# A change to a kernel

A Trainium2 kernel in Tile. Each change is traced through the code before it is run; then its result is given, and at the end why.

## The reference

~~~python
import numpy as np
import jax
import jax.numpy as jnp
def _softmax(x, axis=-1):
    return jax.nn.softmax(x, axis=axis)
def _gelu(x):
    return jax.nn.gelu(x, approximate=True)
def _silu(x):
    return jax.nn.silu(x)
def _sigmoid(x):
    return jax.nn.sigmoid(x)
def _layernorm(x, axis=-1, eps=1e-5):
    m = jnp.mean(x, axis=axis, keepdims=True)
    v = jnp.var(x, axis=axis, keepdims=True)
    return (x - m) / jnp.sqrt(v + eps)
def _scatter_add(tgt, idx, src, axis=0):
    return tgt.at[idx].add(src)
def _segment_sum(src, seg, n):
    return jax.ops.segment_sum(src, seg, n)
kernel_name = 'mk_adj_preln_d2_adj_512_cae5a0'
def setup_inputs(seed: int = 0):
    np.random.seed(seed)
    _w = jnp.asarray
    def _rec_inputs():
        import jax
        import jax.numpy as jnp
        _gk = jax.random.key(seed)
        x = -0.0002928 + 1 * jax.random.normal(jax.random.fold_in(_gk, 1), (4096, 512), jnp.float32)
        _w = (1.0 + jnp.arange(4096, dtype=jnp.float32)) ** -0.5
        _w = _w / _w.mean()
        _pij = jnp.clip(0.000976562 * _w[:, None] * _w[None, :], 0.0, 1.0)
        _a = jax.random.uniform(jax.random.fold_in(_gk, 2), (4096, 4096)) < _pij
        _af = _a.astype(jnp.float32)
        adj = _af
        return x, adj
    x, adj = _rec_inputs()
    def _L0_gnn_setup():
        import jax, jax.numpy as jnp
        import numpy as np
        N = 8192
        D_IN = 512
        D_OUT = 512
        NEG_BIG = -9000000000000000.0
        key = jax.random.key(seed)
        kx, ka, kw, kb, kn, ke = jax.random.split(key, 6)
        x = jax.random.normal(kx, (N, D_IN), dtype=jnp.float32)
        adj = (jax.random.uniform(ka, (N, N)) > 0.9).astype(jnp.float32)
        stdv = 1.0 / np.sqrt(D_OUT)
        weight = jax.random.uniform(kw, (D_IN, D_OUT), minval=-stdv, maxval=stdv, dtype=jnp.float32)
        bias = jax.random.uniform(kb, (D_OUT,), minval=-stdv, maxval=stdv, dtype=jnp.float32)
        node_w = jax.random.uniform(kn, (D_IN, 1), minval=-1.0, maxval=1.0, dtype=jnp.float32)
        stdv_e = 1.0 / np.sqrt(D_IN)
        edge_w = jax.random.uniform(ke, (D_IN, D_IN), minval=-stdv_e, maxval=stdv_e, dtype=jnp.float32)
        return {'x': x, 'adj': adj, 'weight': weight, 'bias': bias, 'node_w': node_w, 'edge_w': edge_w}
    _L0_gnn_all = _L0_gnn_setup()
    _L0_gnn_in = {k: v for k, v in _L0_gnn_all.items() if k in ('weight', 'bias', 'node_w', 'edge_w', )}
    del _L0_gnn_all
    def _L1_gnn_setup():
        import jax, jax.numpy as jnp
        import numpy as np
        N, IN_DIM, H, D = (4096, 512, 8, 64)
        NEG = -1000000000.0
        key = jax.random.key(seed)
        k1, k2, k3, k4, k5, k6 = jax.random.split(key, 6)
        data = jax.random.normal(k1, (N, IN_DIM), dtype=jnp.float32)
        r = jax.random.uniform(k2, (N, N), dtype=jnp.float32)
        connectivity = jnp.where(r < 0.05, 0.0, NEG).astype(jnp.float32)
        lim_w = float(np.sqrt(6.0 / (IN_DIM + H * D)))
        W = jax.random.uniform(k3, (H * D, IN_DIM), jnp.float32, -lim_w, lim_w)
        b = jnp.zeros((H * D,), jnp.float32)
        lim_p = float(np.sqrt(6.0 / (H * D + 1)))
        src_proj = jax.random.uniform(k4, (1, H, D), jnp.float32, -lim_p, lim_p)
        trg_proj = jax.random.uniform(k5, (1, H, D), jnp.float32, -lim_p, lim_p)
        return {'data': data, 'connectivity': connectivity, 'W': W, 'b': b, 'src_proj': src_proj, 'trg_proj': trg_proj}
    _L1_gnn_all = _L1_gnn_setup()
    _L1_gnn_in = {k: v for k, v in _L1_gnn_all.items() if k in ('W', 'b', 'src_proj', 'trg_proj', )}
    del _L1_gnn_all
    return {
        "x": x,
        "adj": adj,
        "L0_gnn_weight": _L0_gnn_in["weight"],
        "L0_gnn_bias": _L0_gnn_in["bias"],
        "L0_gnn_node_w": _L0_gnn_in["node_w"],
        "L0_gnn_edge_w": _L0_gnn_in["edge_w"],
        "L1_gnn_W": _L1_gnn_in["W"],
        "L1_gnn_b": _L1_gnn_in["b"],
        "L1_gnn_src_proj": _L1_gnn_in["src_proj"],
        "L1_gnn_trg_proj": _L1_gnn_in["trg_proj"],
    }
def reference(x, adj, L0_gnn_weight, L0_gnn_bias, L0_gnn_node_w, L0_gnn_edge_w, L1_gnn_W, L1_gnn_b, L1_gnn_src_proj, L1_gnn_trg_proj):
    import jax
    import jax.numpy as jnp
    def _L0_gnn_ref(x, adj, weight, bias, node_w, edge_w):
        import jax, jax.numpy as jnp
        import numpy as np
        N = 8192
        D_IN = 512
        D_OUT = 512
        NEG_BIG = -9000000000000000.0
        node_att = jax.nn.softmax(x @ node_w, axis=0)
        h = x @ edge_w
        e = h @ h.T
        e = jnp.where(adj > 0, e, NEG_BIG)
        edge_att = jax.nn.softmax(e, axis=1)
        combined_att = node_att * edge_att
        support = x @ weight
        output = adj * combined_att @ support
        return output + bias
    def _L1_gnn_ref(data, connectivity, W, b, src_proj, trg_proj):
        import jax, jax.numpy as jnp
        import numpy as np
        N, IN_DIM, H, D = (4096, 512, 8, 64)
        NEG = -1000000000.0
        data1 = (data @ W.T + b).reshape(N, H, D)
        src = jnp.einsum('nhd,xhd->nh', data1, src_proj)
        trg = jnp.einsum('nhd,xhd->nh', data1, trg_proj)
        e = src.T[:, :, None] + trg.T[:, None, :]
        e = jnp.where(e >= 0, e, 0.01 * e)
        e = e + connectivity[None, :, :]
        scores = jax.nn.softmax(e, axis=-1)
        out = jnp.einsum('hnm,hmd->hnd', scores, data1.transpose(1, 0, 2))
        out = out.transpose(1, 0, 2).reshape(N, H * D)
        return out
    h = jnp.maximum(_layernorm(x, axis=-1), 0.0)
    x = x + _L0_gnn_ref(h, adj, L0_gnn_weight, L0_gnn_bias, L0_gnn_node_w, L0_gnn_edge_w)
    h = jnp.maximum(_layernorm(x, axis=-1), 0.0)
    x = x + _L1_gnn_ref(h, adj, L1_gnn_W, L1_gnn_b, L1_gnn_src_proj, L1_gnn_trg_proj)
    return x
~~~

## The kernel

This version passes the check below.

~~~python
from contextlib import ExitStack
import concourse.bass as bass
import concourse.tile as tile
from concourse import bass_isa, mybir
from concourse._compat import with_exitstack
from concourse.masks import make_identity
FP = mybir.dt.float32
AF = mybir.ActivationFunctionType
ALU = mybir.AluOpType
AX = mybir.AxisListType
PSUM = bass.MemoryType.PSUM
DRAM = bass.MemoryType.DRAM
P = 128
NEG_BIG = -9000000000000000.0
LOWEST = -3.0e38
EPS = 1e-5
SLOPE = 0.01
def row_bcast(ap, n, offset=0):
    return bass.AP(tensor=ap.tensor, offset=ap.offset + offset, ap=[[0, P], [1, n]])
@with_exitstack
def kernel_body(
    ctx: ExitStack,
    tc: tile.TileContext,
    x: bass.AP,
    adj: bass.AP,
    adj_t: bass.AP,
    weight: bass.AP,
    bias: bass.AP,
    node_w: bass.AP,
    edge_w: bass.AP,
    w1t: bass.AP,
    b1: bass.AP,
    src_proj: bass.AP,
    trg_proj: bass.AP,
    out: bass.AP,
):
    nc = tc.nc
    N, F = x.shape
    H, D = 8, 64
    HG, WL = 4, 1024
    WT = WL // P
    NT = N // P
    KC = F // P
    BL = 512
    NB = N // BL
    TB = BL // P
    const = ctx.enter_context(tc.tile_pool(name="const", bufs=1))
    dram = ctx.enter_context(tc.tile_pool(name="dram", bufs=1, space=DRAM))
    ident = const.tile([P, P], FP, name="ident")
    make_identity(nc, ident)
    eps = const.tile([P, 1], FP, name="eps")
    nc.vector.memset(eps, EPS)
    x1 = dram.tile([N, F], FP, name="x1")
    z_d = dram.tile([H * NT, P], FP, name="z_d")
    e_d = dram.tile([N, N], FP, name="e_d")
    mx_d = [dram.tile([TB, P], FP, name=f"mx_d{b}") for b in range(NB)]
    xb_d = dram.tile([N, F], FP, name="xb_d")
    big = ctx.enter_context(tc.tile_pool(name="l0", bufs=1))
    sup = big.tile([P, NT, F], FP, name="sup")
    na = big.tile([P, NT], FP, name="na")
    s_n = big.tile([P, H, NT], FP, name="s_n")
    t_m = big.tile([P, H, NT], FP, name="t_m")
    ones = big.tile([P, 1], FP, name="ones")
    nc.vector.memset(ones, 1.0)
    l0 = ExitStack()
    mid = l0.enter_context(tc.tile_pool(name="mid", bufs=1))
    rm = mid.tile([P, NT, NB], FP, name="rm")
    acc_z = mid.tile([P, BL], FP, name="acc_z")
    mb_0 = mid.tile([P, BL], FP, name="mb_0")
    first = ExitStack()
    hep = first.enter_context(tc.tile_pool(name="het", bufs=1))
    he_t = [hep.tile([P, KC, BL], FP, name=f"he_t{b}") for b in range(NB)]
    with tc.tile_pool(name="w0", bufs=1) as wp, tc.tile_pool(name="a0", bufs=2) as ap_, tc.tile_pool(
        name="a0s", bufs=8
    ) as sp, tc.tile_pool(name="a0p", bufs=2, space=PSUM) as pp, tc.manual_schedule():
        we = wp.tile([P, KC, F], FP, name="we")
        ws = wp.tile([P, KC, F], FP, name="ws")
        nw_b = wp.tile([P, F], FP, name="nw_b")
        nw = wp.tile([P, KC], FP, name="nw")
        bias_b = wp.tile([P, F], FP, name="bias_b")
        nc.sync.dma_start(nw, node_w)
        nc.scalar.dma_start(ws, weight.rearrange("(k p) f -> p k f", p=P))
        nc.scalar.dma_start(we, edge_w.rearrange("(k p) f -> p k f", p=P))
        nc.scalar.dma_start(bias_b, row_bcast(bias, F))
        pw = pp.tile([P, KC, P], FP, name="pt")
        for k in range(KC):
            nc.tensor.matmul(pw[:, k, :], nw[:, k:k + 1].to_broadcast([P, P]), ident, start=True, stop=True)
        nc.vector.tensor_copy(nw_b.rearrange("p (k q) -> p k q", k=KC), pw)
        lg = wp.tile([P, NT], FP, name="lg")
        xts, mvs, sds, hs, hts = {}, {}, {}, {}, {}
        def fetch(t):
            xts[t] = sp.tile([P, F], FP, name="xt")
            nc.sync.dma_start(xts[t], x[t * P:(t + 1) * P, :])
        def stats(t):
            st = sp.tile([P, 6], FP, name="st")
            nc.vector.bn_stats(st, xts[t])
            mvs[t] = sp.tile([P, 2], FP, name="mv")
            nc.vector.bn_aggr(mvs[t], st)
            sds[t] = sp.tile([P, 1], FP, name="sd")
            nc.scalar.activation(sds[t], mvs[t][:, 1:2], AF.Sqrt, bias=eps)
        def norm(t):
            rs = sp.tile([P, 1], FP, name="rs")
            nc.vector.reciprocal(rs, sds.pop(t))
            mr = sp.tile([P, 1], FP, name="mr")
            nc.vector.scalar_tensor_tensor(mr, mvs.pop(t)[:, 0:1], -1.0, rs, op0=ALU.mult, op1=ALU.mult)
            hs[t] = sp.tile([P, F], FP, name="h", bufs=5)
            nc.scalar.activation(hs[t], xts[t], AF.Relu, bias=mr, scale=rs)
        def turn(t):
            b, j = divmod(t, TB)
            if j == 0:
                hts[b] = ap_.tile([P, KC, BL], FP, name="h_t")
            h = hs.pop(t)
            pt = pp.tile([P, KC, P], FP, name="pt")
            for k in range(KC):
                nc.tensor.transpose(pt[:, k, :], h[:, k * P:(k + 1) * P], ident)
            hw = sp.tile([P, F], FP, name="hw", bufs=2)
            nc.vector.tensor_tensor_reduce(hw, h, nw_b, 1.0, 0.0, ALU.mult, ALU.add, lg[:, t:t + 1])
            nc.vector.tensor_copy(hts[b][:, :, j * P:(j + 1) * P], pt)
            xb = sp.tile([P, F], FP, name="xb", bufs=1)
            nc.gpsimd.tensor_tensor(xb, xts.pop(t), bias_b, ALU.add)
            nc.gpsimd.dma_start(xb_d[t * P:(t + 1) * P, :], xb)
        def support(t):
            b, j = divmod(t, TB)
            ps = pp.tile([P, F], FP, name="ps")
            for k in range(KC):
                nc.tensor.matmul(ps, hts[b][:, k, j * P:(j + 1) * P], ws[:, k, :],
                                 start=(k == 0), stop=(k == KC - 1))
            nc.vector.tensor_copy(sup[:, t, :], ps)
        def edges(b, d):
            pe = pp.tile([P, BL], FP, name="pe")
            for k in range(KC):
                nc.tensor.matmul(pe, we[:, k, d * P:(d + 1) * P], hts[b][:, k, :],
                                 start=(k == 0), stop=(k == KC - 1))
            nc.scalar.copy(he_t[b][:, d, :], pe)
        done = {fetch: 0, stats: 0, norm: 0}
        def upto(f, t):
            while done[f] < min(t + 1, NT):
                f(done[f])
                done[f] += 1
        def step(t):
            if t < NT:
                ahead = 0 if t < TB else 3
                for u in range(t, t + ahead + 1):
                    upto(fetch, u + 4)
                    upto(stats, u)
                    upto(norm, u)
                    upto(stats, u + 1)
                turn(t)
        for t in range(TB):
            step(t)
            if t > 0:
                support(t - 1)
        support(TB - 1)
        for b in range(NB):
            for j in range(TB):
                edges(b, j)
                step((b + 1) * TB + j)
            if b + 1 < NB:
                for j in range(TB):
                    support((b + 1) * TB + j)
        m1 = sp.tile([P, 1], FP, name="m1")
        nc.vector.tensor_reduce(m1, lg, AX.X, ALU.max)
        m2 = sp.tile([P, 1], FP, name="m2")
        nc.gpsimd.partition_all_reduce(m2, m1, P, bass_isa.ReduceOp.max)
        m3 = sp.tile([P, 1], FP, name="m3")
        nc.vector.tensor_scalar(m3, m2, -1.0, None, ALU.mult)
        s1 = sp.tile([P, 1], FP, name="s1")
        nc.scalar.activation(na, lg, AF.Exp, bias=m3, accum_out=s1)
        s2 = sp.tile([P, 1], FP, name="s2")
        nc.gpsimd.partition_all_reduce(s2, s1, P, bass_isa.ReduceOp.add)
        s3 = sp.tile([P, 1], FP, name="s3")
        nc.vector.reciprocal(s3, s2)
        nc.vector.tensor_scalar(na, na, s3, None, ALU.mult)
    def maxima(i, acc, psum, pool):
        mx = pool.tile([P, TB], FP, name="mx")
        nc.vector.tensor_reduce(mx, rm[:, i * TB:(i + 1) * TB, i:NB], AX.X, ALU.max)
        pc = psum.tile([P, TB, P], FP, name="pt")
        for j in range(TB):
            nc.tensor.transpose(pc[:, j, :], acc[:, j * P:(j + 1) * P], ident)
        cm = pool.tile([P, TB], FP, name="cm")
        nc.vector.tensor_reduce(cm, pc, AX.X, ALU.max)
        nc.vector.tensor_tensor(mx, mx, cm, ALU.max)
        yield
        pm = psum.tile([P, BL], FP, name="pt")
        nc.tensor.transpose(pm[:TB, 0:P], mx, ident)
        ms = pool.tile([TB, P], FP, name="ms")
        nc.vector.tensor_copy(ms, pm[:TB, 0:P])
        nc.gpsimd.dma_start(mx_d[i], ms)
    with tc.tile_pool(name="mx", bufs=1) as mxp, tc.tile_pool(name="b_a", bufs=6) as adjp, tc.tile_pool(
        name="b_e", bufs=4
    ) as esp, tc.tile_pool(name="b_m", bufs=2) as mkp, tc.tile_pool(name="b_s", bufs=2) as sp, tc.tile_pool(
        name="b_p", bufs=6, space=PSUM
    ) as p_e, tc.tile_pool(name="b_x", bufs=2, space=PSUM) as p_x, tc.manual_schedule():
        accs = [mxp.tile([P, BL], FP, name=f"acc{b}") for b in range(NB - 1)] + [acc_z]
        items = [(i, j, t) for i in range(NB) for j in range(i, NB) for t in range(i * TB, (i + 1) * TB)]
        loaded, masks = {}, {}
        def parts(i, j, t):
            w = (j + 1) * BL - t * P if j == i else BL
            return w, (j + 1) * BL - w, P if j == i else 0
        def load(i, j, t):
            w, lo, sk = parts(i, j, t)
            rows = slice(t * P, (t + 1) * P)
            ar = adjp.tile([P, BL], FP, name="ar")
            nc.sync.dma_start(ar[:, :w], adj[rows, lo:lo + w])
            ac = None
            if w > sk:
                ac = adjp.tile([P, BL], FP, name="ac")
                nc.sync.dma_start(ac[:, sk:w], adj_t[rows, lo + sk:lo + w])
            loaded[i, j, t] = ar, ac
        def mask(i, j, t):
            w, lo, sk = parts(i, j, t)
            ar, ac = loaded.pop((i, j, t))
            mk = mkp.tile([P, BL], FP, name="mk")
            nc.vector.tensor_scalar(mk[:, :w], ar[:, :w], 0.0, NEG_BIG, ALU.is_le, ALU.mult)
            mc = None
            if ac is not None:
                mc = mkp.tile([P, BL], FP, name="mc")
                nc.vector.tensor_scalar(mc[:, sk:w], ac[:, sk:w], 0.0, NEG_BIG, ALU.is_le, ALU.mult)
            masks[i, j, t] = mk, mc
        def scores(i, j, t):
            w, lo, sk = parts(i, j, t)
            mk, mc = masks.pop((i, j, t))
            pe = p_e.tile([P, BL], FP, name="pe")
            for k in range(KC):
                nc.tensor.matmul(pe[:, :w], he_t[i][:, k, (t % TB) * P:(t % TB + 1) * P], he_t[j][:, k, BL - w:],
                                 start=(k == 0), stop=(k == KC - 1))
            es = esp.tile([P, BL], FP, name="es")
            nc.scalar.copy(es[:, :w], pe[:, :w])
            nc.gpsimd.dma_start(e_d[t * P:(t + 1) * P, lo:lo + w], es[:, :w])
            nc.vector.tensor_tensor_reduce(mk[:, :w], pe[:, :w], mk[:, :w], 1.0, NEG_BIG, ALU.add, ALU.max,
                                           rm[:, t, j:j + 1])
            if mc is not None:
                acc = accs[j][:, BL - w + sk:]
                if t == 0:
                    nc.vector.tensor_tensor(acc, pe[:, sk:w], mc[:, sk:w], ALU.add)
                else:
                    nc.vector.tensor_tensor(mc[:, sk:w], pe[:, sk:w], mc[:, sk:w], ALU.add)
                    nc.vector.tensor_tensor(acc, acc, mc[:, sk:w], ALU.max)
        nc.vector.memset(accs[0][:, 0:P], LOWEST)
        ends = {}
        for n in range(-6, len(items)):
            for f, ahead in ((load, 6), (mask, 1), (scores, 0)):
                if 0 <= n + ahead < len(items):
                    f(*items[n + ahead])
            if n >= 0:
                i, j, t = items[n]
                if j == NB - 1 and t % TB == TB - 1 and i < NB - 1:
                    ends[n + 2] = ends[n + 3] = maxima(i, accs[i], p_x, sp)
                next(ends.get(n, iter(())), None)
                if (i, j) == (1, 1) and t % TB == TB - 1:
                    nc.sync.dma_start(mb_0, row_bcast(mx_d[0], BL))
    first.close()
    with tc.tile_pool(name="c_a", bufs=11) as adjp, tc.tile_pool(name="c_b", bufs=4) as ebp, tc.tile_pool(
        name="c_e", bufs=9
    ) as etp, tc.tile_pool(name="c_w", bufs=3) as wkp, tc.tile_pool(name="c_t", bufs=3) as atp, tc.tile_pool(
        name="c_m", bufs=2
    ) as mxp, tc.tile_pool(name="c_o", bufs=4) as iop, tc.tile_pool(name="c_s", bufs=2) as sp, tc.tile_pool(
        name="c_p", bufs=1, space=PSUM
    ) as p_o, tc.tile_pool(name="c_q", bufs=3, space=PSUM) as p_t, tc.tile_pool(
        name="c_r", bufs=1, space=PSUM
    ) as p_r, tc.manual_schedule():
        steps = [(b, m) for b in range(NB) for m in range(NT)]
        blk = {}
        src, aj, ex, at = {}, {}, {}, {}
        def rows_of(m):
            return slice(m * P, (m + 1) * P)
        def load(b, m):
            cols = slice(b * BL, (b + 1) * BL)
            if m == 0:
                mb = mxp.tile([P, BL], FP, name="mb") if b else mb_0
                if b:
                    nc.gpsimd.dma_start(mb, row_bcast(mx_d[b], BL))
                blk[b] = [mb, None, None, None]
            if m // TB == b:
                if m % TB == 0:
                    eb = ebp.tile([P, TB, BL], FP, name="eb")
                    for i in range(TB):
                        q = (m + i) * P
                        nc.sync.dma_start(eb[:, i, i * P:], e_d[q:q + P, q:(b + 1) * BL])
                        src[b, m + i] = eb
            elif m // TB < b:
                et = etp.tile([P, BL], FP, name="et")
                nc.sync.dma_start(et, e_d[rows_of(m), cols])
                src[b, m] = et
            elif m % TB == 0:
                eb = ebp.tile([P, TB, BL], FP, name="eb")
                nc.sync.dma_start(eb, e_d[cols, m * P:m * P + BL].rearrange("(j p) f -> p j f", p=P))
                for i in range(TB):
                    src[b, m + i] = eb
            a = adjp.tile([P, BL], FP, name="a")
            nc.sync.dma_start(a, adj_t[rows_of(m), cols])
            aj[b, m] = a
        def turn(b, m):
            i = m % TB
            n = TB if m // TB > b else i if m // TB == b else 0
            eb = src[b, m]
            parts = []
            if n > 0:
                pt = p_t.tile([P, BL], FP, name="pt")
                for j in range(n):
                    nc.tensor.transpose(pt[:, j * P:(j + 1) * P], eb[:, j, i * P:(i + 1) * P], ident)
                parts.append((slice(0, n * P), pt))
            if n < TB:
                parts.append((slice(n * P, BL), eb[:, i, :] if m // TB == b else eb))
            src[b, m] = parts
        def exps(b, m):
            mk = wkp.tile([P, BL], FP, name="mk")
            nc.vector.tensor_scalar(mk, aj[b, m], 0.0, NEG_BIG, ALU.is_le, ALU.mult)
            d = wkp.tile([P, BL], FP, name="d")
            for cs, part in src.pop((b, m)):
                nc.vector.tensor_tensor(d[:, cs], part[:, cs], blk[b][0][:, cs], ALU.subtract)
            nc.vector.tensor_tensor(d, d, mk, ALU.add)
            e = wkp.tile([P, BL], FP, name="ex")
            nc.scalar.activation(e, d, AF.Exp)
            ex[b, m] = e
        def weigh(b, m):
            e = ex[b, m]
            w = atp.tile([P, BL], FP, name="at")
            nc.vector.tensor_tensor(w, e, aj.pop((b, m)), ALU.mult)
            at[b, m] = w
            if m == 0:
                return
            if m == 1:
                racc = mxp.tile([P, BL], FP, name="racc")
                blk[b][1] = racc
                nc.gpsimd.tensor_tensor(racc, ex.pop((b, 0)), e, ALU.add)
            else:
                racc = blk[b][1]
                nc.gpsimd.tensor_tensor(racc, racc, e, ALU.add)
            del ex[b, m]
        def gather(b, m):
            if m == 0:
                blk[b][2] = [p_o.tile([P, F], FP, name=f"po{j}") for j in range(TB)]
                blk[b][3] = []
            if m == TB * 2:
                for j in range(TB):
                    xt = iop.tile([P, F], FP, name="xt")
                    nc.sync.dma_start(xt, xb_d[rows_of(b * TB + j), :])
                    blk[b][3].append(xt)
            mb, racc, po, xts = blk[b]
            last = m == NT - 1
            if last:
                rs = p_r.tile([P, TB], FP, name="rs")
                for j in range(TB):
                    nc.tensor.matmul(rs[:, j:j + 1], racc[:, j * P:(j + 1) * P], ones, start=True, stop=True)
            w = at.pop((b, m))
            for j in range(TB):
                nc.tensor.matmul(po[j], w[:, j * P:(j + 1) * P], sup[:, m, :], start=(m == 0), stop=last)
            if last:
                for j in range(TB):
                    oc = iop.tile([P, F], FP, name="oc")
                    if b < NB - 1:
                        nc.scalar.copy(oc, po[j])
                    left.append((b * TB + j, oc if b < NB - 1 else po[j], oc, rs if j == 0 else None, xts[j]))
        left, scale = [], {}
        def finish():
            t, acc, oc, rs, xt = left.pop(0)
            b, j = divmod(t, TB)
            if j == 0:
                sc = sp.tile([P, TB], FP, name="sc")
                nc.vector.reciprocal(sc, rs)
                nc.vector.tensor_tensor(sc, sc, na[:, b * TB:(b + 1) * TB], ALU.mult)
                scale[b] = sc
            nc.vector.scalar_tensor_tensor(oc, acc, scale[b][:, j:j + 1], xt, op0=ALU.mult, op1=ALU.add)
            nc.gpsimd.dma_start(x1[rows_of(t), :], oc)
        wt = {}
        xl, mvs, sds, hs, hts, vps = {}, {}, {}, {}, {}, {}
        def heads(ap):
            return ap.rearrange("p (h d) -> p h d", h=H)
        def w_fetch():
            wt["w1"] = ebp.tile([P, TB, BL], FP, name="eb")
            nc.scalar.dma_start(wt["w1"], w1t.rearrange("(k p) f -> p k f", p=P))
            for key, ap in (("b", b1), ("s", src_proj), ("t", trg_proj)):
                wt[key] = adjp.tile([P, BL], FP, name="a")
                nc.scalar.dma_start(wt[key], row_bcast(ap, F))
        def fetch(t):
            xl[t] = etp.tile([P, BL], FP, name="et")
            nc.sync.dma_start(xl[t], x1[rows_of(t), :])
        def stats(t):
            st = sp.tile([P, 6], FP, name="st", bufs=4)
            nc.vector.bn_stats(st, xl[t])
            mvs[t] = sp.tile([P, 2], FP, name="mv", bufs=6)
            nc.vector.bn_aggr(mvs[t], st)
            sds[t] = sp.tile([P, 1], FP, name="sd", bufs=6)
            nc.scalar.activation(sds[t], mvs[t][:, 1:2], AF.Sqrt, bias=eps)
        def norm(t):
            rs = sp.tile([P, 1], FP, name="ri", bufs=4)
            nc.vector.reciprocal(rs, sds.pop(t))
            mr = sp.tile([P, 1], FP, name="mr", bufs=4)
            nc.vector.scalar_tensor_tensor(mr, mvs.pop(t)[:, 0:1], -1.0, rs, op0=ALU.mult, op1=ALU.mult)
            hs[t] = atp.tile([P, BL], FP, name="at")
            nc.scalar.activation(hs[t], xl.pop(t), AF.Relu, bias=mr, scale=rs)
        def turn_h(t):
            h = hs.pop(t)
            pt = p_t.tile([P, BL], FP, name="pt")
            for k in range(KC):
                nc.tensor.transpose(pt[:, k * P:(k + 1) * P], h[:, k * P:(k + 1) * P], ident)
            hts[t] = wkp.tile([P, BL], FP, name="d")
            nc.scalar.copy(hts[t], pt)
        def linear(t):
            h_t = hts.pop(t)
            vps[t] = p_o.tile([P, F], FP, name=f"po{t % TB}")
            for k in range(KC):
                nc.tensor.matmul(vps[t], h_t[:, k * P:(k + 1) * P], wt["w1"][:, k, :],
                                 start=(k == 0), stop=(k == KC - 1))
        prs = {}
        def values(t):
            v = sup[:, t, :]
            nc.vector.tensor_tensor(v, vps.pop(t), wt["b"], ALU.add)
            for key, name in (("t", "ex"), ("s", "mk")):
                prs[t, key] = wkp.tile([P, BL], FP, name=name)
                eng = nc.vector if t == NT - 1 and key == "t" else nc.gpsimd
                eng.tensor_tensor(prs[t, key], v, wt[key], ALU.mult)
        def logits(t, keys="ts"):
            for key in keys:
                dst = {"t": t_m, "s": s_n}[key]
                nc.vector.tensor_reduce(dst[:, :, t], heads(prs.pop((t, key))), AX.X, ALU.add)
        tm1 = sp.tile([P, H], FP, name="tm1", bufs=1)
        tmx = sp.tile([H, 1], FP, name="tmx", bufs=1)
        tmb = big.tile([P, H], FP, name="tmb")
        s_d = dram.tile([HG, WT, P], FP, name="s_d")
        end = len(steps)
        def tail(s):
            if s == -6:
                w_fetch()
            if -6 <= s and s + 6 < NT:
                fetch(s + 6)
            if s == -2:
                stats(0)
                stats(1)
                norm(0)
                stats(2)
                norm(1)
            if s >= 0:
                if 0 < s:
                    values(s - 1)
                if s + 2 < NT:
                    norm(s + 2)
                if s + 3 < NT:
                    stats(s + 3)
                if s == 0:
                    turn_h(0)
                if s + 1 < NT:
                    turn_h(s + 1)
                linear(s)
                if s > 1:
                    logits(s - 2)
                if s == WT + 2:
                    pt = p_t.tile([P, BL], FP, name="pt")
                    for h in range(HG):
                        nc.tensor.transpose(pt[:WT, h * P:(h + 1) * P], s_n[:, h, 0:WT], ident)
                    st = sp.tile([WT, HG, P], FP, name="s_t", bufs=1)
                    nc.vector.tensor_copy(st.rearrange("t h p -> t (h p)"), pt[:WT, :])
                    nc.gpsimd.dma_start(s_d.rearrange("h t p -> t h p"), st)
        stages = ((load, 8), (turn, 3), (exps, 2), (weigh, 1), (gather, 0))
        for s in range(-8, end):
            for f, ahead in stages:
                if 0 <= s + ahead < end:
                    f(*steps[s + ahead])
                if f is weigh:
                    if left and s % NT > 1:
                        finish()
                    tail(s - end)
                    if s == 3:
                        ending = maxima(NB - 1, acc_z, p_t, sp)
                    if s in (3, 4):
                        next(ending, None)
        while left:
            finish()
        for s in range(NT):
            tail(s)
        logits(NT - 2, "t")
        nc.vector.tensor_reduce(tm1, t_m[:, :, 0:NT - 1], AX.X, ALU.max)
        values(NT - 1)
        logits(NT - 1, "t")
        nc.vector.tensor_tensor(tm1, tm1, t_m[:, :, NT - 1], ALU.max)
        pt = p_t.tile([P, BL], FP, name="pt")
        nc.tensor.transpose(pt[:H, 0:P], tm1, ident)
        logits(NT - 2, "s")
        nc.vector.tensor_reduce(tmx, pt[:H, 0:P], AX.X, ALU.max)
        logits(NT - 1, "s")
        pb = p_t.tile([P, BL], FP, name="pt")
        nc.tensor.matmul(pb[:, 0:H], tmx.to_broadcast([H, P]), ident[:H, :H], start=True, stop=True)
        nc.vector.tensor_copy(tmb, pb[:, 0:H])
    l0.close()
    l1 = ctx.enter_context(tc.tile_pool(name="l1", bufs=1))
    va = sup.rearrange("p t (h d) -> p t h d", h=H)
    g_m = l1.tile([P, H, NT], FP, name="g_m")
    d_m = l1.tile([P, H, NT], FP, name="d_m")
    ngd_m = l1.tile([P, H // HG, NT], FP, name="ngd_m")
    ld_m = l1.tile([P, H // HG, NT], FP, name="ld_m")
    d0_m = l1.tile([P, H // 2, NT, 2], FP, name="d0_m")
    d0_0 = l1.tile([P, H // 2, P // 4], FP, name="d0_0")
    zo = l1.tile([P, 3], FP, name="zo")
    HV = WL // BL
    JT = BL // P
    Q = P // 4
    BY_DMA = [m for m in range(2, NT - 5) if m % 4 != 1]
    with tc.tile_pool(name="p", bufs=2) as prp, tc.tile_pool(name="e", bufs=3) as ep, tc.tile_pool(
        name="z", bufs=8
    ) as zp, tc.tile_pool(name="e3", bufs=2) as e3p, tc.tile_pool(name="rl", bufs=2) as rlp, tc.tile_pool(
        name="ac", bufs=2
    ) as acp, tc.tile_pool(name="io1", bufs=3) as iop, tc.tile_pool(name="os", bufs=1) as osp, tc.tile_pool(
        name="s1", bufs=1
    ) as sp, tc.tile_pool(name="p_x", bufs=1, space=PSUM) as p_x, tc.tile_pool(
        name="p_v", bufs=1, space=PSUM
    ) as p_v, tc.tile_pool(name="p_t1", bufs=1, space=PSUM) as p_t, tc.manual_schedule():
        groups = [(b, g) for b in range(N // WL) for g in range(H // HG)]
        steps = [(i, m) for i in range(len(groups)) for m in range(NT)]
        zs_, ra, ex, e3, rl, pr, acc, pv, late = {}, {}, {}, {}, {}, {}, {}, {}, {}
        ORDER = (3, 0, 1, 2)
        for t, val in ((d0_0, 0.0), (d0_m, 0.0), (zo[:, 0:2], 0.0), (zo[:, 2:3], 1.0)):
            nc.gpsimd.memset(t, val)
        def tables():
            for h in range(H):
                nc.scalar.activation(s_n[:, h, :], s_n[:, h, :], AF.Relu, bias=tmb[:, h:h + 1])
                if h % 3 == 2:
                    yield
            nc.scalar.activation(s_n, s_n, AF.Exp, scale=-(1.0 - SLOPE))
            yield
            s_f = s_n.rearrange("p h t -> p (h t)")
            for c in range(H * NT // P):
                pz = p_t.tile([P, P], FP, name="pt")
                nc.tensor.transpose(pz, s_f[:, c * P:(c + 1) * P], ident)
                yield
                zt = sp.tile([P, P], FP, name="zt")
                nc.scalar.copy(zt, pz)
                nc.gpsimd.dma_start(z_d[c * P:(c + 1) * P, :], zt)
            yield
        pick = sp.tile([P, 2, 4], FP, name="pick")
        row = ident.rearrange("p (r s) -> p s r", s=Q)
        nc.vector.tensor_copy(pick, row[:, 0:2, :])
        nc.vector.tensor_tensor(pick[:, 1, 0:HV], pick[:, 1, 0:HV], row[:, 2, HV:2 * HV], ALU.add)
        def zload(i, k):
            b, g = groups[i]
            zs_[i, k] = zp.tile([P, WL], FP, name="z")
            nc.sync.dma_start(zs_[i, k], row_bcast(z_d, WL, (g * HG + k) * N + b * WL))
        def load(i, m):
            b, g = groups[i]
            e = ep.tile([P, WL], FP, name="e")
            nc.sync.dma_start(e, adj_t[m * P:(m + 1) * P, b * WL:(b + 1) * WL])
            ra[i, m] = e
            if i + 1 < len(groups) and m in (20, 22, 24, 26):
                zload(i + 1, ORDER[(m - 20) // 2])
        def scale(i, m):
            if i < H // HG:
                for h in range(groups[i][1] * HG + 1, groups[i][1] * HG + 3):
                    nc.scalar.activation(va[:, m, h, :], va[:, m, h, :], AF.Copy, scale=d_m[:, h, m:m + 1])
        def exps(i, m):
            x_ = p_x.tile([P, WL], FP, name="ex")
            nc.scalar.activation(x_, ra.pop((i, m)), AF.Exp)
            ex[i, m] = x_
        def factors(i, m):
            last_exps(i, m)
            relus(i, m)
        def last_exps(i, m):
            h = groups[i][1] * HG
            x_ = e3p.tile([P, WL], FP, name="e3")
            nc.scalar.activation(x_, ra[i, m], AF.Exp, bias=ld_m[:, h // HG, m:m + 1])
            e3[i, m] = x_
        def relus(i, m):
            h = groups[i][1] * HG
            r = rlp.tile([P, WL], FP, name="rl")
            nc.scalar.activation(r, zs_[i, 0], AF.Relu, bias=ngd_m[:, h // HG, m:m + 1], scale=d_m[:, h, m:m + 1])
            rl[i, m] = r
        def weigh(i, m, order=ORDER):
            h = groups[i][1] * HG
            x_ = ex.pop((i, m))
            for k in order:
                w = prp.tile([P, WL], FP, name=f"pr{k}", bufs=2 if k in (1, 2) else 3)
                if k == 0:
                    nc.vector.scalar_tensor_tensor(w, rl.pop((i, m)), ngd_m[:, h // HG, m:m + 1], x_,
                                                   op0=ALU.subtract, op1=ALU.mult)
                else:
                    nc.vector.scalar_tensor_tensor(w, zs_[i, k], g_m[:, h + k, m:m + 1],
                                                   e3.pop((i, m)) if k == 3 else x_,
                                                   op0=ALU.max, op1=ALU.mult)
                pr[i, m, k] = w
            w = pr[i, m, 3]
            if m == 1:
                acc[i, 3] = acp.tile([P, WL], FP, name="acc3")
                nc.gpsimd.tensor_tensor(acc[i, 3], pr[i, 0, 3], w, ALU.add)
            elif 1 < m < NT - 1:
                nc.gpsimd.tensor_tensor(acc[i, 3], acc[i, 3], w, ALU.add)
            if m in BY_DMA:
                n = BY_DMA.index(m)
                if n < 2:
                    acc[i, 0, n] = acp.tile([P, WL], FP, name=f"acc0{n}", bufs=1)
                    nc.gpsimd.dma_start(acc[i, 0, n], pr[i, m, 0])
                else:
                    nc.gpsimd.dma_start(acc[i, 0, n % 2], pr[i, m, 0], accum_op=ALU.add)
        def gather(i, m):
            b, g = groups[i]
            last = m == NT - 1
            if m == 0:
                pv[i] = ([[p_v.tile([P, BL], FP, name=f"pv{c}{q}") for q in range(HV)] for c in range(2)],
                         p_v.tile([P, BL], FP, name="dn"))
            v, dn = pv[i]
            by_pe = [u for u in range(NT) if u not in BY_DMA]
            side = sum(u < m for u in by_pe) % 2
            for c, pair in enumerate(((3, 0), (1, 2))):
                for q in range(HV):
                    for r in (side, 1 - side):
                        k = pair[r]
                        for c0 in range(0, D, Q):
                            nc.tensor.matmul(v[c][q][r * D + c0:r * D + c0 + Q, :],
                                             va[:, m, g * HG + k, c0:c0 + Q],
                                             pr[i, m, k][:, q * BL:(q + 1) * BL], start=(m == 0), stop=last)
            def den(r, w, src, q, **fl):
                nc.tensor.matmul(dn[r * Q:r * Q + w.shape[1], :], w, src[:, q * BL:(q + 1) * BL], **fl)
            for r in (side, 1 - side):
                for q in range(HV):
                    hk = g * 2 + r
                    den(r * HV + q, d0_m[:, hk, m, :] if m else d0_0[:, hk, :], pr[i, m, r + 1], q,
                        start=(m == 0), stop=False)
            if m in by_pe:
                for q in range(HV):
                    den(side * HV + q, zo[:, 1 - side:3], pr[i, m, 0], q, start=False, stop=False)
            if last:
                for q in range(HV):
                    den(HV + q, zo[:, 1:3], pr[i, m, 3], q, start=False, stop=False)
                for q in range(HV):
                    den(q, zo[:, 1:3], acc[i, 0, 1], q, start=False, stop=False)
                for r, a in enumerate((acc[i, 0, 0], acc[i, 3])):
                    for q in range(HV):
                        den(r * HV + q, zo[:, 1:3], a, q, start=False, stop=True)
            for k in range(HG):
                pr.pop((i, m - 1, k), None)
            if last:
                os_ = [[osp.tile([P, BL], FP, name=f"os{c}{q}") for q in range(HV)] for c in range(2)]
                for c in range(2):
                    for q in range(HV):
                        nc.scalar.copy(os_[c][q], v[c][q])
                late[i] = os_, dn
        def denominators(i):
            os_, dn = late.pop(i)
            od = osp.tile([P, BL], FP, name="od")
            nc.scalar.copy(od, dn)
            yield os_
            pd = p_t.tile([P, JT, 2, 4], FP, name="pt")
            for j in range(JT):
                nc.tensor.matmul(pd[:, j, :, :].rearrange("p e r -> p (e r)"), od[:, j * P:(j + 1) * P],
                                 pick.rearrange("p e r -> p (e r)"), start=True, stop=True)
            yield
            rd = sp.tile([P, JT, 2, 4], FP, name="rd")
            nc.vector.reciprocal(rd, pd)
            yield rd
        def share(rd, t, r):
            q, j = divmod(t, JT)
            k = ORDER[r]
            e, r4 = (0, (k - 1) * HV + q) if k in (1, 2) else (1, (HV if k else 0) + q)
            return rd[:, j, e, r4:r4 + 1]
        def turn(os_, t, pt):
            q, j = divmod(t, JT)
            for c in range(2):
                nc.tensor.transpose(pt[:, 2 * c:2 * c + 2, :].rearrange("p k d -> p (k d)"),
                                    os_[c][q][:, j * P:(j + 1) * P], ident)
        def part(ap, i, t, n):
            b, g = groups[i]
            t += b * WT
            return ap[t * P:(t + n) * P, g * HG * D:(g + 1) * HG * D].rearrange("(j p) (h d) -> p j h d", p=P, h=HG)
        def finish(i):
            dens = denominators(i)
            os_ = next(dens)
            yield
            next(dens)
            yield
            rd = next(dens)
            pts, os2 = {}, {}
            for t in range(WT + 4):
                if 0 < t <= WT:
                    if t % 2:
                        o = iop.tile([P, 2, HG, D], FP, name="o")
                    for r, k in enumerate(ORDER):
                        nc.scalar.activation(o[:, (t - 1) % 2, k, :], pts[t - 1][:, r, :], AF.Copy,
                                             scale=share(rd, t - 1, r))
                    if t % 2 == 0:
                        nc.gpsimd.dma_start(o, part(x1, i, t - 2, 2), accum_op=ALU.add)
                        os2[t] = o
                if t - 3 in os2:
                    nc.sync.dma_start(part(out, i, t - 5, 2), os2[t - 3])
                if t < WT:
                    pts[t] = p_t.tile([P, HG, D], FP, name="pt")
                    turn(os_, t, pts[t])
                yield
        def finish_last(i):
            ys = [ep.tile([P, WT // 2, HG, D], FP, name="e") for _ in range(2)]
            for n in range(2):
                nc.sync.dma_start(ys[n], part(x1, i, n * WT // 2, WT // 2))
            yield
            dens = denominators(i)
            os_ = next(dens)
            pts = [p_v.tile([P, HG, D], FP, name=f"pv{c}{q}") for q in range(HV) for c in range(2)]
            xs = p_x.tile([P, 4, HG, D], FP, name="ex")
            pts += [xs[:, n, :, :] for n in range(4)]
            for t in range(4):
                turn(os_, t, pts[t])
            next(dens)
            for t in range(4, WT):
                turn(os_, t, pts[t])
            rd = next(dens)
            o = [prp.tile([P, WT // 2, HG, D], FP, name=f"pr{n + 1}") for n in range(2)]
            for t in range(WT):
                n, j = divmod(t, WT // 2)
                to, y = o[n][:, j, :, :], ys[n][:, j, :, :]
                if t % 3 == 1:
                    for r, k in enumerate(ORDER):
                        nc.scalar.activation(to[:, k, :], pts[t][:, r, :], AF.Copy, scale=share(rd, t, r))
                    nc.gpsimd.tensor_tensor(to, to, y, ALU.add)
                else:
                    for r, k in enumerate(ORDER):
                        nc.vector.scalar_tensor_tensor(to[:, k, :], pts[t][:, r, :], share(rd, t, r), y[:, k, :],
                                                       op0=ALU.mult, op1=ALU.add)
            for t in range(0, WT, 2):
                n, j = divmod(t, WT // 2)
                nc.sync.dma_start(part(out, i, t, 2), o[n][:, j:j + 2, :, :])
            yield
        load(0, 0)
        for k in ORDER:
            zs_[0, k] = zp.tile([P, WL], FP, name="z")
            nc.sync.dma_start(zs_[0, k], row_bcast(s_d, WL, k * WL))
        load(0, 1)
        load(0, 2)
        first_e = ra[0, 0]
        exps(0, 0)
        ra[0, 0] = first_e
        def row_factors(k):
            z = zs_[0, k]
            nc.vector.tensor_scalar(z, z, tmb[:, k:k + 1], 0.0, ALU.add, ALU.max)
            nc.scalar.activation(z, z, AF.Exp, scale=-(1.0 - SLOPE))
        row_factors(3)
        nc.vector.tensor_tensor(t_m, t_m, tmb.unsqueeze(2).to_broadcast([P, H, NT]), ALU.subtract)
        nc.vector.tensor_scalar(ld_m, t_m[:, HG - 1::HG, :], SLOPE, None, ALU.mult)
        nc.scalar.activation(g_m, t_m, AF.Exp, scale=1.0 - SLOPE)
        last_exps(0, 0)
        del ra[0, 0]
        nc.scalar.activation(d_m, t_m, AF.Exp, scale=SLOPE)
        for k in (1, 2, 0):
            row_factors(k)
        nc.vector.scalar_tensor_tensor(ngd_m, g_m[:, 0::HG, :], -1.0, d_m[:, 0::HG, :], op0=ALU.mult, op1=ALU.mult)
        relus(0, 0)
        for t, val in ((d0_0, 0.0), (d0_m, 0.0), (zo[:, 0:2], 0.0), (zo[:, 2:3], 1.0)):
            nc.gpsimd.memset(t, val)
        for g in range(H // HG):
            nc.gpsimd.tensor_copy(d0_m[:, 2 * g:2 * g + 2, :, 0], d_m[:, HG * g + 1:HG * g + 3, :])
        nc.gpsimd.tensor_copy(d0_0[:, :, 0], d0_m[:, :, 0, 0])
        weigh(0, 0, (3, 1, 2, 0))
        scale(0, 0)
        factors(0, 1)
        scale(0, 1)
        stages = ((load, 3), (exps, 1), (weigh, 1), (factors, 2), (scale, 2), (gather, 0))
        for s in range(len(steps)):
            for f, ahead in stages:
                if s + ahead < len(steps):
                    f(*steps[s + ahead])
            if s == 0:
                ending = tables()
            elif s % NT == 0:
                ending = finish(s // NT - 1)
            if s == len(steps) - 2:
                ending = finish_last(len(groups) - 1)
            next(ending, None)
        for _ in ending:
            pass
def kernel(**inputs):
    import numpy as np
    import concourse.bacc as bacc
    from concourse.bass_utils import run_bass_kernel_spmd
    def c(a):
        return np.ascontiguousarray(a)
    g = {k: np.asarray(v) for k, v in inputs.items()}
    arrays = {
        "x": c(g["x"]),
        "adj": c(g["adj"]),
        "adj_t": c(g["adj"].T),
        "weight": c(g["L0_gnn_weight"]),
        "bias": c(g["L0_gnn_bias"]),
        "node_w": c(g["L0_gnn_node_w"].reshape(-1, P).T),
        "edge_w": c(g["L0_gnn_edge_w"]),
        "w1t": c(g["L1_gnn_W"].T),
        "b1": c(g["L1_gnn_b"]),
        "src_proj": c(g["L1_gnn_src_proj"].reshape(-1)),
        "trg_proj": c(g["L1_gnn_trg_proj"].reshape(-1)),
    }
    arrays = {f"in_{k}_dram": v for k, v in arrays.items()}
    nc = bacc.Bacc("TRN2", target_bir_lowering=False, num_devices=1)
    args = [nc.dram_tensor(k, v.shape, mybir.dt.from_np(v.dtype), kind="ExternalInput").ap()
            for k, v in arrays.items()]
    args.append(nc.dram_tensor("out_0_dram", g["x"].shape, FP, kind="ExternalOutput").ap())
    with tile.TileContext(nc) as tc:
        kernel_body(tc, *args)
    r = run_bass_kernel_spmd(nc, [arrays], core_ids=[0])
    return r.results[0]["out_0_dram"]
~~~

## The check

Each version is built for the chip and then run in the instruction-level simulator with its race detector on. The run must end, and the outputs must be finite and agree with the reference within bounds. A version can fail by a data race, a semaphore race, a deadlock, NaN or inf, wrong values, a read of memory that it has not written, or a refusal by the build. The simulator fills memory that was never written with NaN and refuses most reads of bytes that still belong to an earlier tile. Tile gives a tile its slot at its first write; tiles of one tag take their slots in the order in which the code first writes them, while other ready work may be reordered; a deadlock over slots is found when the kernel is built. The race detector takes semaphore waits and drains, with what follows from them, as order. Queue order serves between TensorE's matmuls and transposes, except in the row-tile case below; on another engine it does not order a compute instruction's write after an earlier compute instruction's read, whatever the distance. It also counts as data races, when nothing orders them, two engines on one PSUM bank and 32-partition quadrant, reads included; two matmuls from different row tiles of one tiling mode into one bank and quadrant; and two Pool instructions in which different Q7 cores both read or both write the same 16 partitions, the cores being counted from each operand's start partition. A wait on an engine's compute instruction covers its earlier compute instructions. Most reads of SBUF or PSUM bytes last written under another tensor's name are refused, padding included.

## Change 1, to the kernel above

~~~diff
--- before.py
+++ after.py
@@ -68,8 +68,10 @@
     acc_z = mid.tile([P, BL], FP, name="acc_z")
     mb_0 = mid.tile([P, BL], FP, name="mb_0")
     first = ExitStack()
-    hep = first.enter_context(tc.tile_pool(name="het", bufs=1))
-    he_t = [hep.tile([P, KC, BL], FP, name=f"he_t{b}") for b in range(NB)]
+    he_t = []
+    for b in range(NB):
+        hep = first.enter_context(tc.tile_pool(name=f"het{b}", bufs=1))
+        he_t.append(hep.tile([P, KC, BL], FP, name=f"he_t{b}"))
     with tc.tile_pool(name="w0", bufs=1) as wp, tc.tile_pool(name="a0", bufs=2) as ap_, tc.tile_pool(
         name="a0s", bufs=8
     ) as sp, tc.tile_pool(name="a0p", bufs=2, space=PSUM) as pp, tc.manual_schedule():
@@ -81,7 +83,7 @@
         nc.sync.dma_start(nw, node_w)
         nc.scalar.dma_start(ws, weight.rearrange("(k p) f -> p k f", p=P))
         nc.scalar.dma_start(we, edge_w.rearrange("(k p) f -> p k f", p=P))
-        nc.scalar.dma_start(bias_b, row_bcast(bias, F))
+        nc.gpsimd.dma_start(bias_b, row_bcast(bias, F))
         pw = pp.tile([P, KC, P], FP, name="pt")
         for k in range(KC):
             nc.tensor.matmul(pw[:, k, :], nw[:, k:k + 1].to_broadcast([P, P]), ident, start=True, stop=True)
@@ -89,7 +91,7 @@
         lg = wp.tile([P, NT], FP, name="lg")
         xts, mvs, sds, hs, hts = {}, {}, {}, {}, {}
         def fetch(t):
-            xts[t] = sp.tile([P, F], FP, name="xt")
+            xts[t] = sp.tile([P, F], FP, name="xt", bufs=9)
             nc.sync.dma_start(xts[t], x[t * P:(t + 1) * P, :])
         def stats(t):
             st = sp.tile([P, 6], FP, name="st")
@@ -113,9 +115,9 @@
             pt = pp.tile([P, KC, P], FP, name="pt")
             for k in range(KC):
                 nc.tensor.transpose(pt[:, k, :], h[:, k * P:(k + 1) * P], ident)
-            hw = sp.tile([P, F], FP, name="hw", bufs=2)
+            nc.vector.tensor_copy(hts[b][:, :, j * P:(j + 1) * P], pt)
+            hw = sp.tile([P, F], FP, name="hw", bufs=1)
             nc.vector.tensor_tensor_reduce(hw, h, nw_b, 1.0, 0.0, ALU.mult, ALU.add, lg[:, t:t + 1])
-            nc.vector.tensor_copy(hts[b][:, :, j * P:(j + 1) * P], pt)
             xb = sp.tile([P, F], FP, name="xb", bufs=1)
             nc.gpsimd.tensor_tensor(xb, xts.pop(t), bias_b, ALU.add)
             nc.gpsimd.dma_start(xb_d[t * P:(t + 1) * P, :], xb)
@@ -139,18 +141,29 @@
                 done[f] += 1
         def step(t):
             if t < NT:
-                ahead = 0 if t < TB else 3
-                for u in range(t, t + ahead + 1):
-                    upto(fetch, u + 4)
-                    upto(stats, u)
-                    upto(norm, u)
-                    upto(stats, u + 1)
+                upto(fetch, t + 7)
+                upto(stats, t + 4)
+                upto(norm, t + 3)
                 turn(t)
-        for t in range(TB):
-            step(t)
-            if t > 0:
-                support(t - 1)
-        support(TB - 1)
+        upto(fetch, 7)
+        upto(stats, 1)
+        upto(norm, 0)
+        upto(stats, 2)
+        upto(norm, 1)
+        turn(0)
+        upto(stats, 3)
+        upto(norm, 2)
+        turn(1)
+        support(0)
+        upto(norm, 3)
+        turn(2)
+        support(1)
+        upto(stats, 5)
+        upto(norm, 4)
+        turn(3)
+        support(2)
+        upto(norm, 5)
+        support(3)
         for b in range(NB):
             for j in range(TB):
                 edges(b, j)
@@ -245,9 +258,9 @@
             if n >= 0:
                 i, j, t = items[n]
                 if j == NB - 1 and t % TB == TB - 1 and i < NB - 1:
-                    ends[n + 2] = ends[n + 3] = maxima(i, accs[i], p_x, sp)
+                    ends[n + 2] = ends[n + 5] = maxima(i, accs[i], p_x, sp)
                 next(ends.get(n, iter(())), None)
-                if (i, j) == (1, 1) and t % TB == TB - 1:
+                if (i, j) == (1, 3) and t % TB == TB - 1:
                     nc.sync.dma_start(mb_0, row_bcast(mx_d[0], BL))
     first.close()
     with tc.tile_pool(name="c_a", bufs=11) as adjp, tc.tile_pool(name="c_b", bufs=4) as ebp, tc.tile_pool(
@@ -496,15 +509,17 @@
     JT = BL // P
     Q = P // 4
     BY_DMA = [m for m in range(2, NT - 5) if m % 4 != 1]
-    with tc.tile_pool(name="p", bufs=2) as prp, tc.tile_pool(name="e", bufs=3) as ep, tc.tile_pool(
-        name="z", bufs=8
-    ) as zp, tc.tile_pool(name="e3", bufs=2) as e3p, tc.tile_pool(name="rl", bufs=2) as rlp, tc.tile_pool(
-        name="ac", bufs=2
-    ) as acp, tc.tile_pool(name="io1", bufs=3) as iop, tc.tile_pool(name="os", bufs=1) as osp, tc.tile_pool(
-        name="s1", bufs=1
-    ) as sp, tc.tile_pool(name="p_x", bufs=1, space=PSUM) as p_x, tc.tile_pool(
-        name="p_v", bufs=1, space=PSUM
-    ) as p_v, tc.tile_pool(name="p_t1", bufs=1, space=PSUM) as p_t, tc.manual_schedule():
+    with tc.tile_pool(name="p", bufs=2) as prp, tc.tile_pool(name="rl", bufs=2) as rlp, tc.tile_pool(
+        name="io1", bufs=3
+    ) as iop, tc.tile_pool(name="za", bufs=1) as zp0, tc.tile_pool(name="e3", bufs=2) as e3p, tc.tile_pool(
+        name="zb", bufs=1
+    ) as zp1, tc.tile_pool(name="e", bufs=3) as ep, tc.tile_pool(name="ac", bufs=2) as acp, tc.tile_pool(
+        name="os", bufs=1
+    ) as osp, tc.tile_pool(name="s1", bufs=1) as sp, tc.tile_pool(
+        name="p_x", bufs=1, space=PSUM
+    ) as p_x, tc.tile_pool(name="p_v", bufs=1, space=PSUM) as p_v, tc.tile_pool(
+        name="p_t1", bufs=1, space=PSUM
+    ) as p_t, tc.manual_schedule():
         groups = [(b, g) for b in range(N // WL) for g in range(H // HG)]
         steps = [(i, m) for i in range(len(groups)) for m in range(NT)]
         zs_, ra, ex, e3, rl, pr, acc, pv, late = {}, {}, {}, {}, {}, {}, {}, {}, {}
@@ -533,7 +548,7 @@
         nc.vector.tensor_tensor(pick[:, 1, 0:HV], pick[:, 1, 0:HV], row[:, 2, HV:2 * HV], ALU.add)
         def zload(i, k):
             b, g = groups[i]
-            zs_[i, k] = zp.tile([P, WL], FP, name="z")
+            zs_[i, k] = (zp1 if i % 2 else zp0).tile([P, WL], FP, name=f"z{k}")
             nc.sync.dma_start(zs_[i, k], row_bcast(z_d, WL, (g * HG + k) * N + b * WL))
         def load(i, m):
             b, g = groups[i]
@@ -703,21 +718,26 @@
             for t in range(WT):
                 n, j = divmod(t, WT // 2)
                 to, y = o[n][:, j, :, :], ys[n][:, j, :, :]
-                if t % 3 == 1:
+                if t % 2:
                     for r, k in enumerate(ORDER):
                         nc.scalar.activation(to[:, k, :], pts[t][:, r, :], AF.Copy, scale=share(rd, t, r))
-                    nc.gpsimd.tensor_tensor(to, to, y, ALU.add)
                 else:
                     for r, k in enumerate(ORDER):
                         nc.vector.scalar_tensor_tensor(to[:, k, :], pts[t][:, r, :], share(rd, t, r), y[:, k, :],
                                                        op0=ALU.mult, op1=ALU.add)
+                if t % 2 == 0 and t:
+                    n, j = divmod(t - 1, WT // 2)
+                    to, y = o[n][:, j, :, :], ys[n][:, j, :, :]
+                    nc.vector.tensor_tensor(to, to, y, ALU.add)
+            nc.vector.tensor_tensor(o[1][:, WT // 2 - 1, :, :], o[1][:, WT // 2 - 1, :, :],
+                                    ys[1][:, WT // 2 - 1, :, :], ALU.add)
             for t in range(0, WT, 2):
                 n, j = divmod(t, WT // 2)
                 nc.sync.dma_start(part(out, i, t, 2), o[n][:, j:j + 2, :, :])
             yield
         load(0, 0)
         for k in ORDER:
-            zs_[0, k] = zp.tile([P, WL], FP, name="z")
+            zs_[0, k] = zp0.tile([P, WL], FP, name=f"z{k}")
             nc.sync.dma_start(zs_[0, k], row_bcast(s_d, WL, k * WL))
         load(0, 1)
         load(0, 2)
~~~

### Trace

1. Hunks in order.
 - he_t: one pool `het` becomes eight pools `het{b}`; same names, shapes and bytes.
 - `bias_b` load moves from the scalar queue to gpsimd.
 - `xt` takes bufs=9 (was 8).
 - In `turn`, the `hts` copy moves ahead of `hw`, and `hw` drops to bufs=1.
 - `step` and the prologue are rewritten; fetch, stats and norm run further ahead.
 - Second phase: `ends[n + 2] = ends[n + 5]` (was n + 3), and the `mb_0` load moves from (1, 1) to (1, 3).
 - Last phase: pools reordered, `zp` split into `zp0`/`zp1` with tags `z{k}`, bufs 1.
 - `finish_last`: odd t on ScalarE, adds on VectorE instead of gpsimd.

2. he_t pools. Each holds one [P, 4, 512] fp32 tile, 8 KiB per partition, 64 KiB in all as before. All are entered on `first`, and `first.close()` unwinds them in reverse. No index changes. Closed.

3. `bias_b`. A plain fp32 broadcast load on the gpsimd queue; the Trainium skill allows plain DMAs there. Its reader is `nc.gpsimd.tensor_tensor(xb, xts.pop(t), bias_b, ALU.add)`, a tracked tile, so the completion wait is Tile's. Closed.

4. Space of the first phase: `xt` gains 2 KiB and `hw` loses 2 KiB. Net zero.

5. Does the prologue read anything before its producer? `upto(fetch, 7)` issues xt0..7. Stats 0,1; norm 0; stats 2; norm 1; turn 0; stats 3; norm 2; turn 1; support 0; norm 3; turn 2; support 1; stats 4,5; norm 4; turn 3; support 2; norm 5; support 3. Each norm follows its stats, and each support follows its turn. `h` (5 slots): h4 takes the fifth, and h5 takes the slot of h0, whose readers are in turn(0), earlier. Closed.

6. Steady state. step(4): fetch 8..11, stats 6..8, norm 6,7, turn 4. xt9 takes the slot of xt0, last read in turn(0); at t, xt(t+7) takes that of xt(t-2), read in turn(t-2). h6 takes the slot of h1. At most three `sd` and three `mv` tiles are live, of eight each. At t=31 `min(t + 1, NT)` stops everything at 32. `hts` has two slots, and turn(8), which first writes hts[2], follows edges(0, *) and support(0..3). No cycle over slots.

7. `hw` with one slot: its only accessor is the VectorE write itself; nothing reads it, so no cross-engine reader has to finish. Between two writes of it there are other VectorE instructions, but what orders the second write after the first is the wait that Tile adds. The moved `tensor_copy` writes `hts[b]`, disjoint from `h`, `nw_b`, `lg`. Closed.

8. `maxima` timing. The generator yields once: its first part transposes `acc` and forms `mx`; its second transposes `mx` and issues `nc.gpsimd.dma_start(mx_d[i], ms)`. Each needs its own `next(ends.get(n, iter(())), None)`. Item counts per i are 4·(8−i): 32, 28, 24, 20, 16, 12, 8, 4, in all 144, so n runs to 143. Last n of each i: 31, 59, 83, 103, 119, 131, 139, 143.

9. Keys now set: i=0: 33 and 36; i=1: 61 and 64; i=2: 85 and 88; i=3: 105 and 108; i=4: 121 and 124; i=5: 133 and 136; i=6: 141 and 144. No two collide. Is key 144 ever visited? The loop is `for n in range(-6, len(items))`, which ends at 143. Key 144 is not reached. Under the former n + 3 the key was 142, which was.

10. Could something else resume the generator of i=6? After the loop comes `first.close()`, and `ends` is not named again. The later `ending = maxima(NB - 1, acc_z, p_t, sp)` is for i=7 only and writes `mx_d[7]`. So the second part for i=6 is never issued, and `mx_d[6]`, a DRAM tile of its own name, has no writer at all.

11. Is `mx_d[6]` read? In the third phase `load(b, m)` at m == 0 and b nonzero does `nc.gpsimd.dma_start(mb, row_bcast(mx_d[b], BL))`; b runs 0..7, so b=6 reads it. These 512 maxima then enter `nc.vector.tensor_tensor(d[:, cs], part[:, cs], blk[b][0][:, cs], ALU.subtract)`. The read is unconditional. It is a read of memory that was never written; left alone, the NaN fill would go on into `exps` and from there to `x1`.

12. The moved `mb_0` load. (1, 1) ends at n=35, and `mx_d[0]` is now written at n=36; (1, 3) covers n=40..43, so the load at n=43 follows the write. It is consumed at b=0 of the next phase. This half of the hunk is sound.

13. z pools. Eight 4 KiB tiles become two pools of four tags with one slot each: same 32 KiB. `zload(i + 1, ...)` at m=20..26 writes the pool of the other parity, whose readers were group i−1's `relus` and `weigh`, issued before. Group 0 uses zp0, group 1 zp1. No wait on a later instruction. Closed.

14. `finish_last`. For odd t ScalarE writes `to`; VectorE adds `ys` for t−1 at t=2,4,6, and t=7 after the loop, at `o[1][:, 3]` and `ys[1][:, 3]`. All eight tiles receive their residual once. The operands of those adds are SBUF, and both start at partition 0. PSUM: pts of t=0..3 are separate tags of one bank each, and pts 4..7 are slices of the two-bank `xs` with 1 KiB each (HG·D = 256 fp32); `pv` tiles are [P, HG, D] likewise 1 KiB. Thus pts 4 and 5 share a bank, as do 6 and 7: with t=4 on VectorE and t=5 on ScalarE, the Trainium skill's PSUM page makes a shared bank and quadrant a collision unless ordered. The Tile notes give bank-level tracking within a tensor, and `xs` is one tile, so those accesses are serialised. Closed.

15. Weighing. The forward-running schedules, the pools and the last phase hold up. The certain fault is the generator of i=6: key 144 lies one past the last n, so `mx_d[6]` is never written and is read at b=6 on every schedule. Whether the builder refuses the reader of a tile without a first write, or the simulator stops at that DMA, rests on code not printed; in either case the defect is a read of unwritten memory. NaN in `x1` would come only later. The forecast is a failure as a read of never-written memory.

Verdict before the run: it reads memory that it has not written, or goes out of bounds (chance of passing: 3 in 100).

### Result

The version produced NaN or inf.

~~~text
NonfiniteError: mx_d6_76 has 65536 nan elements, 100%
~~~

## Trying a fix

Steps 9 to 11 hold: mx_d6 is mx_d[6], left unwritten because key 144 exceeds 143. The 65536 elements are 128 partitions times 512, its broadcast at b=6. Clamping the second key to the last item supplies the missing resume and leaves the other delays alone.

~~~diff
--- before.py
+++ after.py
@@ -259,5 +259,5 @@
                 i, j, t = items[n]
                 if j == NB - 1 and t % TB == TB - 1 and i < NB - 1:
-                    ends[n + 2] = ends[n + 5] = maxima(i, accs[i], p_x, sp)
+                    ends[n + 2] = ends[min(n + 5, len(items) - 1)] = maxima(i, accs[i], p_x, sp)
                 next(ends.get(n, iter(())), None)
                 if (i, j) == (1, 3) and t % TB == TB - 1:
~~~

For i=6 the keys become 141 and 143, so both halves run and mx_d[6] is written before its load. No other generator has key 143, and the first half still precedes the second. No tile or byte is added. The remaining risk is a fault in the last phase that the NaN hid, in the split z pools or finish_last; their slots and order recount cleanly. Chance of passing: 90 in 100.

The patched version passed the check.

The run confirms that i=6's second part now executes and no further fault appears in the simulator; the patched version was not run on a chip. It cures the fault and adds no wait beyond those of the instructions it restores: only i=6 gives up one item of the longer delay, its halves lying two items apart instead of three. Draining the leftover generator after the loop would do too. No hunk was tested alone, so none is proven by itself.

## Why change 1 failed

The deciding rule comes from the code: a generator needs one `next` per part, and the only write of a `mx_d` tile stands after the `yield`. Before the change `n + 3` gave i=6 key 142, inside the loop, which protected its write.

The fault is not the simulator's alone: no instruction writes `mx_d[6]`, so on hardware the exponents for the rows of block 6 would be shifted by whatever that DRAM held. A finite shift cancels against the row sum unless the exponentials overflow or vanish, so the harm depends on those bytes; it was not run.

The trace in hindsight. The cause was reached, but the failure was reported in another form: a read of never-written memory was forecast, and the run ended on NaN. Steps 8 to 11 decided it, and their counts recount correctly. Step 1 says that fetch, stats and norm run further ahead; that holds for the first four tiles only. From `step(4)` on, both versions reach fetch t+7, stats t+4 and norm t+3 before `turn(t)`.

Step 15 forecast "a failure as a read of never-written memory". The check reported the unwritten read itself as NaN, likely at the broadcast load. Step 15 also left open whether the builder or simulator would refuse the reader; the program was built, and the NaN fill was what stopped it.

The patched version keeps the other hunks, so the doubts closed in steps 2 to 7 and 12 to 14 gave no failure in its simulator run.

To carry over. When a change delays a later part of a generator by a key into a loop's index, compute that key for the last producer and compare it with the loop's final index. In the simulator, an fp32 DRAM tile whose only write sits in an unreached part is met as its NaN fill at the first load.
